# Tile-by-tile start-up: the first batch's input load, layer-norm statistics and transposes done one row tile at a time

A Trainium2 kernel in raw Bass, reviewed for correctness before it was run.

## The reference

~~~python
import numpy as np
import jax
import jax.numpy as jnp
def _softmax(x, axis=-1):
    return jax.nn.softmax(x, axis=axis)
def _gelu(x):
    return jax.nn.gelu(x, approximate=True)
def _silu(x):
    return jax.nn.silu(x)
def _sigmoid(x):
    return jax.nn.sigmoid(x)
def _layernorm(x, axis=-1, eps=1e-05):
    m = jnp.mean(x, axis=axis, keepdims=True)
    v = jnp.var(x, axis=axis, keepdims=True)
    return (x - m) / jnp.sqrt(v + eps)
def _scatter_add(tgt, idx, src, axis=0):
    return tgt.at[idx].add(src)
def _segment_sum(src, seg, n):
    return jax.ops.segment_sum(src, seg, n)
kernel_name = 'mk_sandwich_d1_jaxref_r4_ffcc90'
def setup_inputs(seed: int=0):
    np.random.seed(seed)
    _w = jnp.asarray
    def _L0_attn_setup():
        import jax, jax.numpy as jnp
        import numpy as np
        DIM = 512
        N_HEADS = 32
        N_KV_HEADS = 8
        HEAD_DIM = 64
        REPEATS = N_HEADS // N_KV_HEADS
        SLIDING_WINDOW = 256
        EPS = 1e-06
        B, T = (2, 512)
        def _alibi_slopes(n):
            r = 2.0 ** (-8.0 / n)
            return jnp.asarray([r ** i for i in range(n)], dtype=jnp.float32)
        def _rms_norm(x, w, eps):
            var = jnp.mean(x * x, axis=-1, keepdims=True)
            return x * jax.lax.rsqrt(var + eps) * w
        key = jax.random.key(seed)
        ks = jax.random.split(key, 6)
        s = 0.02
        return {'x': jax.random.normal(ks[0], (B, T, DIM), jnp.float32), 'wq': jax.random.normal(ks[1], (N_HEADS * HEAD_DIM, DIM), jnp.float32) * s, 'wk': jax.random.normal(ks[2], (N_KV_HEADS * HEAD_DIM, DIM), jnp.float32) * s, 'wv': jax.random.normal(ks[3], (N_KV_HEADS * HEAD_DIM, DIM), jnp.float32) * s, 'wo': jax.random.normal(ks[4], (DIM, N_HEADS * HEAD_DIM), jnp.float32) * s, 'q_norm_w': jnp.ones((N_HEADS * HEAD_DIM,), jnp.float32), 'k_norm_w': jnp.ones((N_KV_HEADS * HEAD_DIM,), jnp.float32)}
    _L0_attn_in = _L0_attn_setup()
    def _L0_ffn_setup():
        import jax, jax.numpy as jnp
        import numpy as np
        HIDDEN = 512
        INTER = 1408
        B, S = (2, 512)
        def _ternary(key, shape):
            return jax.random.randint(key, shape, -1, 2).astype(jnp.float32)
        key = jax.random.key(seed)
        ks = jax.random.split(key, 7)
        x = jax.random.normal(ks[0], (B, S, HIDDEN), dtype=jnp.float32)
        gate_w = _ternary(ks[1], (INTER, HIDDEN))
        up_w = _ternary(ks[2], (INTER, HIDDEN))
        down_w = _ternary(ks[3], (HIDDEN, INTER))
        gate_s = jax.random.uniform(ks[4], (INTER,), minval=0.01, maxval=0.1, dtype=jnp.float32)
        up_s = jax.random.uniform(ks[5], (INTER,), minval=0.01, maxval=0.1, dtype=jnp.float32)
        down_s = jax.random.uniform(ks[6], (HIDDEN,), minval=0.01, maxval=0.1, dtype=jnp.float32)
        return {'x': x, 'gate_w': gate_w, 'up_w': up_w, 'down_w': down_w, 'gate_s': gate_s, 'up_s': up_s, 'down_s': down_s}
    _L0_ffn_in = _L0_ffn_setup()
    _d = {'L0_attn_x': _L0_attn_in['x'], 'L0_attn_wq': _L0_attn_in['wq'], 'L0_attn_wk': _L0_attn_in['wk'], 'L0_attn_wv': _L0_attn_in['wv'], 'L0_attn_wo': _L0_attn_in['wo'], 'L0_attn_q_norm_w': _L0_attn_in['q_norm_w'], 'L0_attn_k_norm_w': _L0_attn_in['k_norm_w'], 'L0_ffn_gate_w': _L0_ffn_in['gate_w'], 'L0_ffn_up_w': _L0_ffn_in['up_w'], 'L0_ffn_down_w': _L0_ffn_in['down_w'], 'L0_ffn_gate_s': _L0_ffn_in['gate_s'], 'L0_ffn_up_s': _L0_ffn_in['up_s'], 'L0_ffn_down_s': _L0_ffn_in['down_s']}
    _x0 = _d['L0_attn_x']
    _d['L0_attn_x'] = jax.random.normal(jax.random.fold_in(jax.random.key(seed), 1), (4, 512, 512), dtype=_x0.dtype)
    del _x0
    return _d
def reference(L0_attn_x, L0_attn_wq, L0_attn_wk, L0_attn_wv, L0_attn_wo, L0_attn_q_norm_w, L0_attn_k_norm_w, L0_ffn_gate_w, L0_ffn_up_w, L0_ffn_down_w, L0_ffn_gate_s, L0_ffn_up_s, L0_ffn_down_s):
    def _L0_attn_ref(x, wq, wk, wv, wo, q_norm_w, k_norm_w):
        import jax, jax.numpy as jnp
        import numpy as np
        DIM = 512
        N_HEADS = 32
        N_KV_HEADS = 8
        HEAD_DIM = 64
        REPEATS = N_HEADS // N_KV_HEADS
        SLIDING_WINDOW = 256
        EPS = 1e-06
        B, T = (2, 512)
        def _alibi_slopes(n):
            r = 2.0 ** (-8.0 / n)
            return jnp.asarray([r ** i for i in range(n)], dtype=jnp.float32)
        def _rms_norm(x, w, eps):
            var = jnp.mean(x * x, axis=-1, keepdims=True)
            return x * jax.lax.rsqrt(var + eps) * w
        bsz, seqlen, _ = x.shape
        xq = _rms_norm(x @ wq.T, q_norm_w, EPS)
        xk = _rms_norm(x @ wk.T, k_norm_w, EPS)
        xv = x @ wv.T
        xq = xq.reshape(bsz, seqlen, N_HEADS, HEAD_DIM).transpose(0, 2, 1, 3)
        xk = xk.reshape(bsz, seqlen, N_KV_HEADS, HEAD_DIM).transpose(0, 2, 1, 3)
        xv = xv.reshape(bsz, seqlen, N_KV_HEADS, HEAD_DIM).transpose(0, 2, 1, 3)
        xk = jnp.repeat(xk, REPEATS, axis=1)
        xv = jnp.repeat(xv, REPEATS, axis=1)
        pos = jnp.arange(seqlen)
        dist = pos[None, :] - pos[:, None]
        slopes = _alibi_slopes(N_HEADS)
        alibi = slopes[:, None, None] * dist.astype(jnp.float32)
        allowed = (dist <= 0) & (dist >= -SLIDING_WINDOW)
        bias = jnp.where(allowed[None], alibi, -jnp.inf)
        scale = 1.0 / jnp.sqrt(jnp.asarray(HEAD_DIM, jnp.float32))
        scores = jnp.einsum('bhtd,bhsd->bhts', xq, xk) * scale + bias[None]
        attn = jax.nn.softmax(scores, axis=-1)
        out = jnp.einsum('bhts,bhsd->bhtd', attn, xv)
        out = out.transpose(0, 2, 1, 3).reshape(bsz, seqlen, N_HEADS * HEAD_DIM)
        return out @ wo.T
    def _L0_ffn_ref(x, gate_w, up_w, down_w, gate_s, up_s, down_s):
        import jax, jax.numpy as jnp
        import numpy as np
        HIDDEN = 512
        INTER = 1408
        B, S = (2, 512)
        def _ternary(key, shape):
            return jax.random.randint(key, shape, -1, 2).astype(jnp.float32)
        b, s, h = x.shape
        xf = x.reshape(b * s, h)
        g = jnp.einsum('th,ih->ti', xf, gate_w) * gate_s
        u = jnp.einsum('th,ih->ti', xf, up_w) * up_s
        hdn = jax.nn.silu(g) * u
        out = jnp.einsum('ti,hi->th', hdn, down_w) * down_s
        return out.reshape(b, s, -1)
    x = L0_attn_x
    x = x + _layernorm(_L0_attn_ref(_layernorm(x, axis=-1), L0_attn_wq, L0_attn_wk, L0_attn_wv, L0_attn_wo, L0_attn_q_norm_w, L0_attn_k_norm_w), axis=-1)
    x = x + _layernorm(_L0_ffn_ref(_layernorm(x, axis=-1), L0_ffn_gate_w, L0_ffn_up_w, L0_ffn_down_w, L0_ffn_gate_s, L0_ffn_up_s, L0_ffn_down_s), axis=-1)
    return x
_drawn_inputs = setup_inputs
def setup_inputs(seed=0):
    import zlib
    import numpy as np
    out = dict(_drawn_inputs(seed))
    spreads = {'L0_attn_q_norm_w': (1.0, 0.2), 'L0_attn_k_norm_w': (1.0, 0.2)}
    factors = {}
    for name, (base, spread) in spreads.items():
        noise = np.random.default_rng([zlib.crc32(name.encode()), seed]).standard_normal(out[name].shape)
        drawn = base * np.exp(spread * noise) if base else spread * noise
        out[name] = jnp.asarray(drawn.astype(out[name].dtype))
    for name, factor in factors.items():
        out[name] = (out[name] * factor).astype(out[name].dtype)
    return out
~~~

## The kernel before

This version passed the check below.

Parts that the change does not touch are left out, as marked.

~~~python
from contextlib import ExitStack
import concourse.bass as bass
import numpy as np
from concourse import mybir
F32 = mybir.dt.float32
F32R = mybir.dt.float32r
F16 = mybir.dt.float16
ACT = mybir.ActivationFunctionType
ALU = mybir.AluOpType
P = 128
B, T, D = 4, 512, 512
H, G, HD = 32, 8, 64
REP = H // G
WINDOW = 256
INTER = 1408
KC = D // P
TT = T // P
QC, KVC = H * HD // P, G * HD // P
WQKV = (H + 2 * G) * HD
NB = WINDOW // P + 1
WIN = NB * P
IC = INTER // P
RMS_EPS, LN_EPS = 1e-6, 1e-5
BIG = 1e30
VSCALE = 1024.0
NGEMM = QC + KVC + TT
NSQ = QC + KVC - 2
TAIL_BANKS = (6, 4)
QK_RING = 4
LATE = 6
WBLOCKS = WQKV // T
WEIGHTS_DUE = (1, 5, 9, 13, QC + 2)
UNITS = 2 * TT * REP
LAG = TT + 1
STEP = 6
START = 2
LAGS = {"split": 3, "scores": 0, "transpose": 2, "exps": 0, "invert_sums": 1, "weigh": 4, "take": 5}
OF_FOUR_HEADS = ("invert_sums", "take")
DRAIN = max(LAGS.values())
RING = 4
PIECE = 3
DMA = 16
RATIO = 2.0 ** (-8.0 / H)
TINY = 1e-30
CONSTANTS = 6
def projection_schedule():
    order, norms, late = [], iter(range(LATE)), iter(range(LATE, QC + KVC))
    for n in range(NGEMM):
# ... lines 49 to 54 left out
        if n == QC + KVC + 1:
            order.append(("root", 1))
    return order
def feed_forward_pieces():
    return [(kind, c, min(PIECE, IC - c)) for c in range(0, IC, PIECE) for kind in ("gate", "up", "down")]
SCHEDULE = projection_schedule()
PIECES = feed_forward_pieces()
# ... lines 62 to 72 left out
def due(n, u):
    for stage, lag in LAGS.items():
        nn, uu = (n, u - lag) if u >= lag else (n - 1, UNITS + u - lag)
        if uu < UNITS and not (isinstance(nn, int) and nn < 0) and (stage not in OF_FOUR_HEADS or uu % REP == REP - 1):
            yield stage, nn, uu
def at_least(eng, sem, value):
    if isinstance(value, int) and value <= 0:
        return
    eng.wait_ge(sem, value)
def part_products(a_hi, a_lo, b_hi, b_lo):
    return ((a_hi, b_hi), (a_lo, b_hi), (a_hi, b_lo))
def window(i):
    first = max(0, i - NB + 1)
    return first, i - first + 1, (first - i + NB - 1) * P
def qk_stores(b, f):
    return DMA * ((QC + KVC) // QK_RING * b + f // QK_RING)
def sandwich_layer(nc, x, wqT, wkT, wvT, woT, q_norm, k_norm, gateT, upT, downT, gate_s, up_s, down_s, out):
    x_t = x.rearrange("b (i p) d -> b p i d", p=P)
    out_t = out.rearrange("b (i p) d -> b p i d", p=P)
    x_flat = x.rearrange("b (i p) d -> (b i) p d", p=P)
    q_scr = nc.dram_tensor("q_scr", [B * H, HD, 2, T], F32, kind="Internal").ap()
    k_scr = nc.dram_tensor("k_scr", [B * G, HD, 2, T], F32, kind="Internal").ap()
    v_scr = nc.dram_tensor("v_scr", [B * G, P, TT, 2 * HD], F16, kind="Internal").ap()
    o_scr = nc.dram_tensor("o_scr", [B * TT, TT, P, 2 * REP * HD], F32, kind="Internal").ap()
    vn_scr = nc.dram_tensor("vn_scr", [P, G * HD], F32, kind="Internal").ap()
    z_scr = nc.dram_tensor("z_scr", [B * TT, P, D], F32, kind="Internal").ap()
    with ExitStack() as ctx:
        def sb(scope, name, shape, dt=F32):
            return scope.enter_context(nc.sbuf_tensor(name, shape, dt))
        def sem(name):
            return ctx.enter_context(nc.semaphore(name))
        def sems(names):
            return [sem(name) for name in names.split()]
        bank = [ctx.enter_context(nc.psum_tensor(f"bank{i}", [P, 512], F32)) for i in range(8)]
        ident = sb(ctx, "ident", [P, P])
        ones = sb(ctx, "ones", [P, P])
        stats = sb(ctx, "stats", [P, TT, 6])
        moments = sb(ctx, "moments", [P, TT, 2])
        var_eps = sb(ctx, "var_eps", [P, TT])
        rstd = sb(ctx, "rstd", [P, TT])
        minus_half = sb(ctx, "minus_half", [P, TT])
# ... lines 114 to 118 left out
        with ExitStack() as s1:
# ... lines 120 to 122 left out
            xT_lo = sb(s1, "xT_lo", [P, KC, T], F32R)
            x_in = sb(s1, "x_in", [P, TT, D])
            raw = sb(s1, "raw", [P, QC + KVC, T])
            square = sb(s1, "square", [P, 2, T])
# ... lines 127 to 160 left out
        with ExitStack() as s4:
# ... lines 162 to 182 left out
            z_res = sb(s4, "z_res", [P, TT, D])
        const_ready, x_loaded, norm_loaded, norm_ready, vn_stored = sems(
            "const_ready x_loaded norm_loaded norm_ready vn_stored")
        w_loaded = sems("w_loaded0 w_loaded1")
        w_hi_ready, w_ready, v_squared, v_norm_psum, v_norm_ready, v_inv_ready, v_scaled = sems(
            "w_hi_ready w_ready v_squared v_norm_psum v_norm_ready v_inv_ready v_scaled")
        ln_stats, ln_moments, ln_var, ln_rstd, ln_done = sems("ln_stats ln_moments ln_var ln_rstd ln_done")
        xT_psum, xT_hi_ready, xT_ready, gemm_done = sems("xT_psum xT_hi_ready xT_ready gemm_done")
        raw_ready, sq_ready, acc_ready, ssq_psum, root_ready, inv_ready = sems(
            "raw_ready sq_ready acc_ready ssq_psum root_ready inv_ready")
# ... lines 193 to 203 left out
        y_stats, y_moments, y_var, y_rstd, y_normed, z_ready, z_stored = sems(
            "y_stats y_moments y_var y_rstd y_normed z_ready z_stored")
        lo_ready, lo_counted, lo_summed = sems("lo_ready lo_counted lo_summed")
        f_loaded = sems("f_loaded0 f_loaded1")
        f_hi_ready, f_ready, scales_loaded, z_loaded, z_stats, z_moments, z_var, z_rstd, z_normed = sems(
            "f_hi_ready f_ready scales_loaded z_loaded z_stats z_moments z_var z_rstd z_normed")
        zT_psum, zT_hi_ready, zT_ready, gu_psum, silu_ready, hid_ready, h_hi_ready, h_ready = sems(
            "zT_psum zT_hi_ready zT_ready gu_psum silu_ready hid_ready h_hi_ready h_ready")
        down_done, ys_ready, f_stats, f_moments, f_var, f_rstd, f_normed, f_sum, res_loaded, out_stored = sems(
            "down_done ys_ready f_stats f_moments f_var f_rstd f_normed f_sum res_loaded out_stored")
        def piece(j):
            kind, at, size = PIECES[j]
            if kind == "down":
                src = f_stage[:, j % 2, 0:size * D].rearrange("p (c d) -> p c d", c=size)
                return (src, *(dn[at // PIECE][:, part] for part in range(2)))
            src = f_stage[:, j % 2, 0:KC * P * size].rearrange("p (k n) -> p k n", k=KC)
            g = ("gate", "up").index(kind)
            return (src, *(gu[at // PIECE][:, part, :, g] for part in range(2)))
        block = ctx.enter_context(nc.Block())
        def hold(eng):
            eng.sem_inc(held, 1)
        @block.sync
        def _(sp):
            w_src = [wqT[:, T * j:T * j + T] for j in range(H * HD // T)] + [wkT, wvT]
            def load_weights(j):
                at_least(sp, w_ready, j - 1)
                sp.dma_start(w_stage[:, j % 2], w_src[j].rearrange("(k p) n -> p k n", p=P)).then_inc(w_loaded[j % 2], DMA)
            sp.dma_start(x_in[:], x_t[0]).then_inc(x_loaded, DMA)
            load_weights(0)
            sp.dma_start(qn_raw[:], q_norm).then_inc(norm_loaded, DMA)
            sp.dma_start(norm_w[:, QC:], k_norm).then_inc(norm_loaded, DMA)
            for j in range(1, WBLOCKS):
                load_weights(j)
            def project(b, last=False):
                if not last:
                    sp.wait_ge(xT_psum, KC * b + KC)
                    sp.dma_start(x_in[:], x_t[bass.ds(b + 1, 1)].rearrange("a p i d -> p (a i) d")).then_inc(x_loaded, DMA)
                for kind, n in SCHEDULE:
                    if kind == "gemm" and n == QC + 1 and isinstance(b, int) and b == 0:
                        sp.wait_ge(v_norm_ready, 1)
                        sp.dma_start(vn_scr, raw[:, QC + KVC - 1]).then_inc(vn_stored, DMA)
                    if kind == "gemm" and n == NGEMM - 1:
                        sp.wait_ge(v_ready, TT * b + TT)
                        sp.dma_start(v_scr[bass.ds(b * G, G)].rearrange("g p i n -> p g (i n)"),
                                     v_out[:].rearrange("p g i t d -> p g (i t d)")).then_inc(v_stored, DMA)
                    if kind == "root" and n == 0 and last:
                        stage1_stored(b)
                        sp.wait_ge(vn_stored, DMA)
                        sp.wait_ge(gemm_done, NGEMM * b + QC)
                        load_heads(0, 0)
                        load_heads(0, 1)
                    if kind == "norm":
                        store_qk(b, n)
                    if kind == "late norm" and not (isinstance(b, int) and b == 0):
                        store_qk(b - 1, n)
            def store_qk(b, f):
# ... lines 260 to 300 left out
            def attend(n, tile=None, wo=False):
# ... lines 302 to 314 left out
                if tile is not None:
                    t = TT * tile[0] + tile[1]
                    if not isinstance(t, int):
                        store_z(t - 1)
                    load_residual(t)
# ... lines 320 to 387 left out
        def _(pool):
            nc.gpsimd.memset(ident[:], 0.0).then_inc(const_ready, 1)
            nc.gpsimd.memset(ones[:], 1.0).then_inc(const_ready, 1)
            nc.gpsimd.memset(minus_half[:], -0.5).then_inc(const_ready, 1)
            nc.gpsimd.memset(eps_rms[:], RMS_EPS).then_inc(const_ready, 1)
            nc.gpsimd.memset(eps_tiny[:], TINY).then_inc(const_ready, 1)
            pool.wait_ge(const_ready, 5)
            nc.gpsimd.affine_select(out=ident[:], in_=ident[:], compare_op=ALU.not_equal, fill=1.0, base=0,
                                    pattern=[[-1, P]], channel_multiplier=1).then_inc(const_ready, 1)
            def inverse_root(count, var_ready, value, done):
                pool.wait_ge(var_ready, value)
                nc.gpsimd.tensor_tensor(out=rstd[:, 0:count], in0=var_eps[:, 0:count], in1=minus_half[:, 0:count],
                                        op=ALU.pow).then_inc(done, 1)
            inverse_root(TT, ln_var, 1, ln_rstd)
            nc.gpsimd.iota(dist[:], pattern=[[-1, WIN]], base=WINDOW, channel_multiplier=1,
                           allow_small_or_imprecise_dtypes=True).then_inc(dist_ready, 1)
# ... lines 404 to 412 left out
            with pool.Fori(1, B) as b:
                inverse_root(TT, ln_var, b + 1, ln_rstd)
            def make_bias(n, q, s):
                at_least(pool, u_ready, UNITS * (n - 1) + UNITS // 2 * (s + 1))
# ... lines 417 to 448 left out
            def attend(n, q, tile=None, wo=False):
# ... lines 450 to 452 left out
                for i in range(TT):
                    finish_o(n, q, 0, i)
                    if wo and i in (1, 2):
                        split_wo(n - 1, i - 1)
                    if i == 0 and tile is not None and not (isinstance(tile, int) and tile == 0):
                        add_residual(tile - 1)
                make_bias(n + 1, q + 1, 0)
# ... lines 460 to 504 left out
        def _(act):
            act.wait_ge(const_ready, CONSTANTS)
            nc.scalar.activation(warm[:], ones[:, 0:1], ACT.Sqrt)
            def round_xT(b):
                at_least(act, gemm_done, NGEMM * b)
                for kc in range(KC):
                    act.wait_ge(xT_psum, KC * b + kc + 1)
                    nc.scalar.activation(xT_hi[:, kc], bank[4 + kc][:], ACT.Copy).then_inc(xT_hi_ready, 1)
            def norm(b, f):
# ... lines 514 to 534 left out
            def project(b, last=False):
                first = isinstance(b, int) and b == 0
                for kind, n in SCHEDULE:
                    if kind == "norm":
# ... lines 539 to 608 left out
            def attend(n, tile=None):
                for u in range(UNITS):
                    unit_work(n, u)
                    if isinstance(n, int) and n == 0 and u + LATE < QC + KVC:
                        norm(B - 1, u + LATE)
                    m, at = divmod(u - START - 1, STEP)
# ... lines 615 to 639 left out
            def feed_forward(m, last=False):
                for c in range(IC):
                    C = IC * m + c
                    act.wait_ge(gu_psum, 2 * C + 1)
                    at_least(act, hid_ready, C)
                    nc.scalar.activation(silu[:], bank[2 * (c % 2)][:], ACT.Silu, scale=gate_sc[:, c:c + 1]).then_inc(silu_ready, 1)
                    act.wait_ge(hid_ready, C + 1)
                    at_least(act, down_done, C - 1 + (c == 0))
                    nc.scalar.activation(h_hi[:, c % 2], hid[:], ACT.Copy).then_inc(h_hi_ready, 1)
                    if isinstance(m, int) and m == 0 and c + 3 < len(PIECES):
                        if c == 0:
                            act.wait_ge(z_stored, DMA * B * TT)
                        round_piece(c + 3)
                if not last:
                    round_zT(m + 1)
            feed_forward(0)
            with act.Fori(1, B - 1) as m:
                feed_forward(m)
            feed_forward(B - 1, last=True)
        @block.vector
        def _(dve):
            def layer_stats(k, loaded, value, tiles, stats_ready, moments_ready, var_ready):
                count = len(tiles)
                dve.wait_ge(loaded, value)
                for i, tile in enumerate(tiles):
                    nc.vector.bn_stats(stats[:, i], tile).then_inc(stats_ready, 1)
                for i in range(count):
                    dve.wait_ge(stats_ready, count * k + i + 1)
                    hold(dve)
                    nc.vector.bn_aggr(moments[:, i], stats[:, i]).then_inc(moments_ready, 1)
                dve.wait_ge(moments_ready, count * k + count)
                nc.vector.tensor_scalar_add(var_eps[:, 0:count], moments[:, 0:count, 1], LN_EPS).then_inc(var_ready, 1)
            def layer_norm(k, dst, src, i, rstd_ready, normed):
                dve.wait_ge(rstd_ready, k + 1)
                nc.vector.tensor_scalar(dst, src, moments[:, i, 0:1], rstd[:, i:i + 1], ALU.subtract, ALU.mult).then_inc(normed, 1)
            def stats_x(b):
                layer_stats(b, x_loaded, DMA * (b + 1), [x_in[:, i] for i in range(TT)], ln_stats, ln_moments, ln_var)
            def norm_x(b):
                for i in range(TT):
                    layer_norm(b, x_in[:, i], x_in[:, i], i, ln_rstd, ln_done)
            def split_xT(b):
                for kc in range(KC):
                    dve.wait_ge(xT_hi_ready, KC * b + kc + 1)
                    nc.vector.tensor_tensor(xT_lo[:, kc], bank[4 + kc][:], xT_hi[:, kc].bitcast(F32), ALU.subtract).then_inc(xT_ready, 1)
            def split_weights(j):
                dve.wait_ge(w_hi_ready, j + 1)
                nc.vector.tensor_tensor(w_lo[:, j], w_stage[:, j % 2], w_hi[:, j].bitcast(F32), ALU.subtract).then_inc(w_ready, 1)
            def scale_v():
                dve.wait_ge(w_loaded[1], DMA * WBLOCKS // 2)
                dve.wait_ge(v_norm_ready, 1)
                nc.vector.reciprocal(inv_rms[:, 1], raw[:, QC + KVC - 1]).then_inc(v_inv_ready, 1)
                dve.wait_ge(v_inv_ready, 1)
                nc.vector.tensor_tensor(w_stage[:, 1], w_stage[:, 1], inv_rms[:, 1:2].broadcast_to([P, KC, T]), ALU.mult).then_inc(v_scaled, 1)
            def split_raw(b, f):
                dve.wait_ge(qk_hi_ready, (QC + KVC) * b + f + 1)
                nc.vector.tensor_tensor(qk[:, f % QK_RING, 1], raw[:, f], qk[:, f % QK_RING, 0].bitcast(F32), ALU.subtract).then_inc(qk_ready, 1)
            def norm(b, f):
                dve.wait_ge(inv_ready, 2 * b + f // QC + 1)
                nc.vector.scalar_tensor_tensor(raw[:, f], raw[:, f], norm_w[:, f:f + 1], inv_rms[:, f // QC],
                                               ALU.mult, ALU.mult).then_inc(scaled, 1)
                if f:
                    split_raw(b, f - 1)
                if f == QC + KVC - 1:
                    split_raw(b, f)
            def project(b, last=False):
                first = isinstance(b, int) and b == 0
                for kind, n in SCHEDULE:
                    if kind == "norm":
                        norm(b, n)
                    elif kind == "late norm":
                        if not first:
                            norm(b - 1, n)
                    elif kind == "root":
                        dve.wait_ge(root_ready, 2 * b + n + 1)
                        nc.vector.reciprocal(inv_rms[:, n], inv_rms[:, n]).then_inc(inv_ready, 1)
                    elif n < QC + KVC:
                        if first and n == QC + 1:
                            scale_v()
                        if first and n in WEIGHTS_DUE:
                            split_weights(WEIGHTS_DUE.index(n) + 1)
                        if not last and n == QC - 4:
                            stats_x(b + 1)
                        if n not in (0, QC):
                            m = n - 1 - n // QC
                            dve.wait_ge(sq_ready, (QC + KVC) * b + n + 1)
                            at_least(dve, acc_ready, NSQ * b + m)
                            nc.vector.tensor_tensor(sum_sq[:, n // QC], sum_sq[:, n // QC], square[:, m % 2], ALU.add).then_inc(acc_ready, 1)
                    else:
                        if n == QC + KVC and not last:
                            norm_x(b + 1)
                        if n == NGEMM - 1 and not last:
                            split_xT(b + 1)
                        dve.wait_ge(v_hi_ready, TT * b + n - QC - KVC + 1)
                        i = n - QC - KVC
                        nc.vector.tensor_tensor(v_out[:, :, i, 1], bank[n % 4][:].rearrange("p (g d) -> p g d", g=G), v_out[:, :, i, 0],
                                                ALU.subtract).then_inc(v_ready, 1)
            stats_x(0)
            split_weights(0)
            norm_x(0)
            dve.wait_ge(norm_loaded, 2 * DMA)
            nc.vector.tensor_scalar_mul(norm_w[:, 0:QC], qn_raw[:], -HD ** -0.5).then_inc(norm_ready, 1)
            split_xT(0)
            dve.wait_ge(norm_ready, 1)
            project(0)
            with dve.Fori(1, B - 1) as b:
                project(b)
            project(B - 1, last=True)
            def add_bias(n, u):
                A, i = UNITS * n + u, u // REP % TT
                _, tiles, at = window(i)
                w = P * tiles
                if u % (UNITS // 2) == 0:
                    dve.wait_ge(bias_ready, 2 * n + 2 * u // UNITS + 1)
                dve.wait_ge(s_psum, A + 1)
                at_least(dve, p_ready, A - RING + 1)
                hold(dve)
                nc.vector.tensor_tensor_reduce(out=u_sb[:, u % RING, 0:w], in0=bank[u % 2][:, 0:w],
                                               in1=bias[:, 2 * u // UNITS, u % REP, at:at + w], scale=1.0, scalar=BIG,
                                               op0=ALU.add, op1=ALU.min, accum_out=low[:, u % RING:u % RING + 1]).then_inc(u_ready, 1)
            def split_pT(n, u):
                w = P * window(u // REP % TT)[1]
                dve.wait_ge(pT_hi_ready, UNITS * n + u + 1)
                nc.vector.tensor_tensor(pT_lo[:, u % RING, 0:w], bank[2 + u % 2][:, 0:w], pT_hi[:, u % RING, 0:w],
                                        ALU.subtract).then_inc(pT_ready, 1)
            def invert_sums(n, u):
                a = 2 * TT * n + u // REP
                dve.wait_ge(p_ready, UNITS * n + u + 1)
                at_least(dve, o_mid_ready, a - 1)
                nc.vector.reciprocal(inv_sum[:, u // REP % 2], p_sum[:, u // REP % TT]).then_inc(inv_sum_ready, 1)
            def take_values(n, u):
                a = 2 * TT * n + u // REP
                dve.wait_ge(pv_done, UNITS * n + u + 1)
                at_least(dve, o_mid_ready, a - 1)
                nc.vector.tensor_copy(o_raw[:, u // REP % 2].rearrange("p r d -> p (r d)"),
                                      bank[4 + u // REP % 2][:, 0:REP * HD]).then_inc(o_raw_ready, 1)
            def split_oT(t, m, banks=(6,)):
                dve.wait_ge(oT_hi_ready, 4 * t + m + 1)
                nc.vector.tensor_tensor(oT_lo[:, m % 2].rearrange("p c n -> p (c n)"), bank[banks[m % len(banks)]][:],
                                        oT_hi[:, m % 2].rearrange("p c n -> p (c n)").bitcast(F32), ALU.subtract).then_inc(oT_ready, 1)
            def stats_y(t, acc):
                layer_stats(t, oT_used, 4 * t + 4, [acc[:]], y_stats, y_moments, y_var)
            def norm_y(t, acc):
                at_least(dve, z_ready, t)
# ... lines 783 to 788 left out
            def attend(n, tile=None):
                for u in range(UNITS):
                    unit_work(n, u)
                    if isinstance(n, int) and n == 0 and u + LATE < QC + KVC:
                        norm(B - 1, u + LATE)
                    m, at = divmod(u - START - 2, STEP)
                    if tile is not None and m in range(4) and at == 0:
                        split_oT(tile, m)
                    if u == START and tile is not None and not (isinstance(tile, int) and tile == 0):
                        norm_y(tile - 1, bank[7])
                if tile is not None:
# ... lines 800 to 803 left out
            def stats_z(m):
                layer_stats(m, z_loaded, DMA * (m + 1), [z_in[:, i] for i in range(TT)], z_stats, z_moments, z_var)
            def norm_z(m):
                for i in range(TT):
                    layer_norm(m, z_in[:, i], z_in[:, i], i, z_rstd, z_normed)
            def split_zT(m):
                for kc in range(KC):
                    dve.wait_ge(zT_hi_ready, KC * m + kc + 1)
                    nc.vector.tensor_tensor(zT_lo[:, kc], bank[kc][:], zT_hi[:, kc].bitcast(F32), ALU.subtract).then_inc(zT_ready, 1)
            def split_piece(j):
                src, hi, lo = piece(j)
                dve.wait_ge(f_hi_ready, j + 1)
                nc.vector.tensor_tensor(lo, src, hi.bitcast(F32), ALU.subtract).then_inc(lo_ready, 1)
                dve.wait_ge(lo_ready, j + 1)
                nc.vector.tensor_scalar(src, lo.bitcast(F32), 0.0, 0.0, ALU.not_equal, ALU.add,
                                        accum_out=lo_counts[:, j:j + 1]).then_inc(f_ready, 1)
                if j == len(PIECES) - 1:
                    dve.wait_ge(f_ready, j + 1)
                    nc.vector.tensor_reduce(lo_count[:], lo_counts[:], mybir.AxisListType.X, ALU.add).then_inc(lo_counted, 1)
            def finish_tile(k):
                t, acc, acc_before = B * TT - LAG + k, bank[5 + 2 * (k % 2)], bank[7 - 2 * (k % 2)]
# ... lines 825 to 840 left out
            def feed_forward(m, last=False):
                first = isinstance(m, int) and m == 0
                for c in range(IC):
                    C = IC * m + c
# ... lines 845 to 848 left out
                    dve.wait_ge(gu_psum, 2 * C + 2)
                    dve.wait_ge(silu_ready, C + 1)
                    at_least(dve, h_ready, C)
                    nc.vector.scalar_tensor_tensor(hid[:], bank[2 * (c % 2) + 1][:], up_sc[:, c:c + 1], silu[:],
                                                   ALU.mult, ALU.mult).then_inc(hid_ready, 1)
                    dve.wait_ge(h_hi_ready, C + 1)
                    nc.vector.tensor_tensor(h_lo[:, c % 2], hid[:], h_hi[:, c % 2].bitcast(F32), ALU.subtract).then_inc(h_ready, 1)
                    if first and c + 3 < len(PIECES):
                        split_piece(c + 3)
                if not last:
                    split_zT(m + 1)
                dve.wait_ge(down_done, IC * (m + 1))
                at_least(dve, out_stored, DMA * m)
                for i in range(TT):
                    nc.vector.tensor_tensor(y_s[:, i], bank[4 + i][:], down_sc[:], ALU.mult).then_inc(ys_ready, 1)
                layer_stats(m, ys_ready, TT * (m + 1), [y_s[:, i] for i in range(TT)], f_stats, f_moments, f_var)
                for i in range(TT):
                    layer_norm(m, y_s[:, i], y_s[:, i], i, f_rstd, f_normed)
            dve.wait_ge(scales_loaded, 3 * DMA)
            feed_forward(0)
            with dve.Fori(1, B - 1) as m:
                feed_forward(m)
            feed_forward(B - 1, last=True)
        @block.tensor
        def _(pe):
            pe.wait_ge(const_ready, CONSTANTS)
            def transpose_x(b):
                pe.wait_ge(ln_done, TT * b + TT)
                at_least(pe, root_ready, 2 * b)
                for kc in range(KC):
                    for i in range(TT):
                        last = nc.tensor.transpose(bank[4 + kc][:, P * i:P * i + P], x_in[:, i, P * kc:P * kc + P], ident[:])
                    last.then_inc(xT_psum, 1)
            def sum_squares(b, n):
                pe.wait_ge(acc_ready, NSQ * b + (NSQ if n else QC - 1))
                pe.wait_ge(sq_ready, (QC + KVC) * b + (QC + KVC if n else QC))
                at_least(pe, root_ready, 2 * (b - 1) + n + 1)
                if n and isinstance(b, int) and b == 0:
                    pe.wait_ge(v_norm_ready, 1)
                nc.tensor.matmul(bank[6 + n][:], ones[:], sum_sq[:, n], start=True, stop=True).then_inc(ssq_psum, 1)
            def project(b, last=False):
                first = isinstance(b, int) and b == 0
                for n in range(NGEMM):
                    if first and n == QC:
                        for kc in range(KC):
                            pe.wait_ge(v_squared, kc + 1)
                            mm = nc.tensor.matmul(bank[7][:], ones[:], raw[:, QC + kc], start=(kc == 0), stop=(kc == KC - 1))
                        mm.then_inc(v_norm_psum, 1)
                    if first and n % 4 == 0:
                        pe.wait_ge(w_ready, n // 4 + 1)
                    if n < 4:
                        at_least(pe, v_ready, TT * (b - 1) + n + 1)
                    else:
                        pe.wait_ge(sq_ready, (QC + KVC) * b + n - 4 + 1)
                    if n == NGEMM - 1 and not last:
                        transpose_x(b + 1)
                    for kc in range(KC):
# ... lines 906 to 914 left out
                        for k, (lhs, rhs) in enumerate(parts):
                            mm = nc.tensor.matmul(bank[n % 4][:], lhs, rhs, start=(kc == 0 and k == 0), stop=(kc == KC - 1 and k == 2))
                    mm.then_inc(gemm_done, 1)
                    if n == QC + 1:
                        sum_squares(b, 0)
# ... lines 920 to 926 left out
            def scores(n, u):
# ... lines 928 to 933 left out
                for part in range(2):
                    mm = nc.tensor.matmul(bank[u % 2][:, 0:w], q_st[:, s, r, P * i:P * i + P],
                                          k_st[:, s, part, P * key:P * key + w], start=(part == 0), stop=(part == 1))
                mm.then_inc(s_psum, 1)
            def transpose_p(n, u):
                A, tiles = UNITS * n + u, window(u // REP % TT)[1]
                pe.wait_ge(p_ready, A + 1)
                at_least(pe, pT_ready, A - 1)
                for j in range(tiles):
                    mm = nc.tensor.transpose(bank[2 + u % 2][:, P * j:P * j + P], p_sb[:, u % RING, P * j:P * j + P], ident[:])
                mm.then_inc(pT_psum, 1)
            def weigh_values(n, u):
                A, s, r, ring = UNITS * n + u, 2 * u // UNITS, u % REP, u % RING
# ... lines 947 to 953 left out
                for j in range(tiles):
                    hi, lo = pT_hi[:, ring, P * j:P * j + P], pT_lo[:, ring, P * j:P * j + P]
                    v_hi, v_lo = v_st[:, s, key + j, 0:HD], v_st[:, s, key + j, HD:2 * HD]
                    nc.tensor.matmul(acc, hi, v_hi, start=(j == 0), stop=False, skip_group_check=True)
                    nc.tensor.matmul(acc, hi, v_lo, start=False, stop=False, skip_group_check=True)
                    mm = nc.tensor.matmul(acc, lo, v_hi, start=False, stop=(j == tiles - 1), skip_group_check=True)
                mm.then_inc(pv_done, 1)
            def transpose_o(t, m, banks=(6,)):
                if m == 0:
                    pe.wait_ge(tile_loaded, DMA * (t + 1))
                at_least(pe, oT_ready, 4 * t + m + 1 - len(banks))
                for c in range(4):
                    mm = nc.tensor.transpose(bank[banks[m % len(banks)]][:, P * c:P * c + P], o_in[:, m, P * c:P * c + P], ident[:])
                mm.then_inc(oT_psum, 1)
            def project_o(t, m, products, acc):
                for j in products:
# ... lines 970 to 973 left out
                    lhs, rhs = part_products(oT_hi[:, m % 2, c], oT_lo[:, m % 2, c], wo_hi[:, chunk], wo_lo[:, chunk])[k]
                    mm = nc.tensor.matmul(acc[:], lhs, rhs, start=(chunk == 0 and k == 0), stop=(chunk == QC - 1 and k == 2))
                    if j == 11:
                        mm.then_inc(oT_used, 1)
            def unit_work(n, u):
                for stage, nn, uu in due(n, u):
# ... lines 980 to 982 left out
            def attend(n, tile=None):
                for u in range(UNITS):
                    unit_work(n, u)
                    if tile is not None:
# ... lines 987 to 990 left out
                        if m in range(4):
                            if m == 0 and at == 0:
                                at_least(pe, y_normed, tile)
                                if isinstance(tile, int):
                                    pe.wait_ge(wo_ready, QC)
                            project_o(tile, m, (2 * at, 2 * at + 1), bank[7])
# ... lines 997 to 1008 left out
            def transpose_z(m):
                pe.wait_ge(z_normed, TT * m + TT)
                for kc in range(KC):
                    at_least(pe, hid_ready, IC * m if kc < 2 else IC * m - 1)
                    for i in range(TT):
                        mm = nc.tensor.transpose(bank[kc][:, P * i:P * i + P], z_in[:, i, P * kc:P * kc + P], ident[:])
                    mm.then_inc(zT_psum, 1)
            finish_tile(B * TT - LAG, bank[5])
            transpose_z(0)
# ... lines 1018 to 1020 left out
            def products(lhs, rhs, exact):
                return [p for k, p in enumerate(part_products(*lhs, *rhs)) if k != {"lhs": 1, "rhs": 2}.get(exact)]
            def accumulate(acc, products, first, last):
                for k, (lhs, rhs) in enumerate(products):
                    mm = nc.tensor.matmul(acc, lhs, rhs, start=(first and k == 0), stop=(last and k == len(products) - 1))
                return mm
            def gate_and_up(m, c, exact):
                C = IC * m + c
                for g in range(2):
                    if c:
                        at_least(pe, hid_ready, C - 1)
                    for kc in range(KC):
                        if c == 0 and g == 0:
                            pe.wait_ge(zT_ready, KC * m + KC)
                        w = [gu[c // PIECE][:, part, kc, g, P * (c % PIECE):P * (c % PIECE) + P] for part in range(2)]
                        mm = accumulate(bank[2 * (c % 2) + g][:], products(w, (zT_hi[:, kc], zT_lo[:, kc]), "lhs" if exact else None),
                                        kc == 0, kc == KC - 1)
                    mm.then_inc(gu_psum, 1)
            def down(m, c, exact):
                if isinstance(m, int) and m == 0 and c % PIECE == 0:
                    pe.wait_ge(f_ready, c + 3)
                    if c == 0:
                        pe.wait_ge(y_normed, B * TT)
                pe.wait_ge(h_ready, IC * m + c + 1)
                for i in range(TT):
# ... lines 1046 to 1048 left out
                    w = [dn[c // PIECE][:, part, c % PIECE] for part in range(2)]
                    mm = accumulate(bank[4 + i][:], products(h, w, "rhs" if exact else None), c == 0, c == IC - 1)
                mm.then_inc(down_done, 1)
            def feed_forward(m, last=False, exact=False):
                for c in range(IC):
                    if isinstance(m, int) and m == 0 and c % PIECE == 0:
                        pe.wait_ge(f_ready, c + 2)
                    gate_and_up(m, c, exact)
# ... lines 1057 to 1074 left out
def kernel(L0_attn_x, L0_attn_wq, L0_attn_wk, L0_attn_wv, L0_attn_wo, L0_attn_q_norm_w, L0_attn_k_norm_w,
# ... lines 1076 to 1078 left out
    def columns(a):
        return a.reshape(-1, P).T
    arrays = {
        "x": L0_attn_x, "wqT": np.transpose(L0_attn_wq), "wkT": np.transpose(L0_attn_wk),
# ... lines 1083 to 1088 left out
    args = {name: nc.dram_tensor(name, a.shape, mybir.dt.from_np(a.dtype), kind="ExternalInput").ap() for name, a in arrays.items()}
    out = nc.dram_tensor("out", (B, T, D), F32, kind="ExternalOutput").ap()
# ... lines 1091 to 1094 left out
~~~

## The change

The start of the kernel waits for one large load of `x_in` before any statistics can begin. The change splits that load into `TT` DMAs of one row tile each, and lets VectorE run `bn_stats` and `bn_aggr` on each tile as it arrives. VectorE then normalises before it splits the first weight block, and TensorE transposes each normalised tile as soon as `ln_done` counts it. Later batches keep the single load, with their `x_loaded` targets shifted by the extra DMAs.

~~~diff
--- before.py
+++ after.py
@@ -227,9 +227,10 @@
             w_src = [wqT[:, T * j:T * j + T] for j in range(H * HD // T)] + [wkT, wvT]
             def load_weights(j):
                 at_least(sp, w_ready, j - 1)
                 sp.dma_start(w_stage[:, j % 2], w_src[j].rearrange("(k p) n -> p k n", p=P)).then_inc(w_loaded[j % 2], DMA)
-            sp.dma_start(x_in[:], x_t[0]).then_inc(x_loaded, DMA)
+            for i in range(TT):
+                sp.dma_start(x_in[:, i], x_t[0, :, i]).then_inc(x_loaded, DMA)
             load_weights(0)
             sp.dma_start(qn_raw[:], q_norm).then_inc(norm_loaded, DMA)
             sp.dma_start(norm_w[:, QC:], k_norm).then_inc(norm_loaded, DMA)
             for j in range(1, WBLOCKS):
@@ -668,13 +669,24 @@
                     hold(dve)
                     nc.vector.bn_aggr(moments[:, i], stats[:, i]).then_inc(moments_ready, 1)
                 dve.wait_ge(moments_ready, count * k + count)
                 nc.vector.tensor_scalar_add(var_eps[:, 0:count], moments[:, 0:count, 1], LN_EPS).then_inc(var_ready, 1)
+            def first_stats():
+                for i in range(TT):
+                    dve.wait_ge(x_loaded, DMA * (i + 1))
+                    nc.vector.bn_stats(stats[:, i], x_in[:, i]).then_inc(ln_stats, 1)
+                    if i:
+                        dve.wait_ge(ln_stats, i)
+                        nc.vector.bn_aggr(moments[:, i - 1], stats[:, i - 1]).then_inc(ln_moments, 1)
+                dve.wait_ge(ln_stats, TT)
+                nc.vector.bn_aggr(moments[:, TT - 1], stats[:, TT - 1]).then_inc(ln_moments, 1)
+                dve.wait_ge(ln_moments, TT)
+                nc.vector.tensor_scalar_add(var_eps[:], moments[:, :, 1], LN_EPS).then_inc(ln_var, 1)
             def layer_norm(k, dst, src, i, rstd_ready, normed):
                 dve.wait_ge(rstd_ready, k + 1)
                 nc.vector.tensor_scalar(dst, src, moments[:, i, 0:1], rstd[:, i:i + 1], ALU.subtract, ALU.mult).then_inc(normed, 1)
             def stats_x(b):
-                layer_stats(b, x_loaded, DMA * (b + 1), [x_in[:, i] for i in range(TT)], ln_stats, ln_moments, ln_var)
+                layer_stats(b, x_loaded, DMA * (TT + b), [x_in[:, i] for i in range(TT)], ln_stats, ln_moments, ln_var)
             def norm_x(b):
                 for i in range(TT):
                     layer_norm(b, x_in[:, i], x_in[:, i], i, ln_rstd, ln_done)
             def split_xT(b):
@@ -732,11 +744,11 @@
                         dve.wait_ge(v_hi_ready, TT * b + n - QC - KVC + 1)
                         i = n - QC - KVC
                         nc.vector.tensor_tensor(v_out[:, :, i, 1], bank[n % 4][:].rearrange("p (g d) -> p g d", g=G), v_out[:, :, i, 0],
                                                 ALU.subtract).then_inc(v_ready, 1)
-            stats_x(0)
+            first_stats()
+            norm_x(0)
             split_weights(0)
-            norm_x(0)
             dve.wait_ge(norm_loaded, 2 * DMA)
             nc.vector.tensor_scalar_mul(norm_w[:, 0:QC], qn_raw[:], -HD ** -0.5).then_inc(norm_ready, 1)
             split_xT(0)
             dve.wait_ge(norm_ready, 1)
@@ -872,8 +884,16 @@
         @block.tensor
         def _(pe):
             pe.wait_ge(const_ready, CONSTANTS)
             def transpose_x(b):
+                if isinstance(b, int) and b == 0:
+                    for i in range(TT):
+                        pe.wait_ge(ln_done, i + 1)
+                        for kc in range(KC):
+                            mm = nc.tensor.transpose(bank[4 + kc][:, P * i:P * i + P], x_in[:, i, P * kc:P * kc + P], ident[:])
+                            if i == TT - 1:
+                                mm.then_inc(xT_psum, 1)
+                    return
                 pe.wait_ge(ln_done, TT * b + TT)
                 at_least(pe, root_ready, 2 * b)
                 for kc in range(KC):
                     for i in range(TT):
~~~

## The check

The check is the build for the chip, then a run in the instruction-level simulator with its race detector on. The run must end, and the outputs must be finite and agree with the reference within bounds. The ways it can end:

A. it passes
B. a data race: two accesses to the same memory (SBUF, PSUM or DRAM) that nothing orders, a PSUM bank conflict among them
C. a semaphore race: a wait that different increments can meet, or an increment or clear that is not ordered with a wait and can change what the wait sees
D. deadlock or hang: instructions wait on each other for ever, whether the build finds the cycle, the simulator stops, or the run times out
E. NaN or inf turns up in an output or on the way
F. wrong values: finite, but they differ from the reference by more than the check allows
G. a read of memory that was never written or still holds another tile's data, or an access out of bounds
H. the build refuses the kernel: no space, an operand or instruction that the hardware rules do not allow, or a check of the builder such as low-precision accumulation
I. the chip stops the program with an error

## The review, before the run

**`x_loaded`, first batch (least trusted).** SP now issues four DMAs with nothing between them: `sp.dma_start(x_in[:, i], x_t[0, :, i]).then_inc(x_loaded, DMA)`. All four raise one semaphore and can be in flight together. VectorE waits on partial totals: `dve.wait_ge(x_loaded, DMA * (i + 1))`, that is 16, 32, 48 and 64.

Only 64 names a unique state. The Trainium skill's DMA page says that a DMA's 16 is a sum of separate completions by up to 16 engines. It adds that DMAs from one issuing engine do not complete in FIFO order, and that two in flight on one semaphore can fill each other's count.

With 128 partitions each DMA spreads over 16 engines. Twelve completions from tile 0 and four from tile 1 already make 16. `bn_stats(stats[:, 0], x_in[:, 0])` may then start while four engines' share of tile 0 is missing. The same holds at 32 and 48. Nothing else orders those reads after their own DMA.

The old code had one DMA here and waited for its full 16. Elsewhere the kernel avoids this pattern. Weight blocks use `w_loaded[j % 2]`, and feed-forward pieces have `f_loaded0 f_loaded1`. `norm_loaded` and `scales_loaded` are shared, but are awaited only at their full totals, `2 * DMA` and `3 * DMA`. A race detector should object to a wait that several unordered increments can meet. It might name the resulting read of `x_in` instead.

**`x_loaded`, later batches.** Four DMAs come first, then one per batch. `DMA * (TT + b)` gives 80, 96 and 112 for b = 1, 2, 3, which are the full totals. Each reload follows `sp.wait_ge(xT_psum, KC * b + KC)`, so only one is in flight. Safe.

**`ln_stats`, `ln_moments`, `ln_var`.** `first_stats` raises them by 4, 4 and 1, as `layer_stats` did for k = 0. The later targets `count * k + i + 1` still fit. `bn_aggr` of tile i-1 waits for `ln_stats >= i`, and VectorE alone raises that in order. `var_eps` waits for `ln_moments >= TT`. Safe.

**Missing `hold(dve)`.** `layer_stats` puts `hold(dve)` before `bn_aggr`; `first_stats` does not. The wait itself is still there, so the order is kept. A build rule that needs the hold is not visible. Small risk.

**Order on VectorE.** `norm_x(0)` now precedes `split_weights(0)`. It needs `ln_rstd`, which Pool gives after `ln_var >= 1` and its constants. Neither depends on `w_ready`. SP's third weight load waits for `w_ready >= 1`, and the `x_in` and norm loads are issued before it. No cycle is seen.

**TensorE transposes.** `pe.wait_ge(ln_done, i + 1)` matches the in-order `layer_norm` increments, and tile i is not written again until the reload. Interleaving `bank[4 + kc]` writes disjoint columns, and no transpose accumulates. `xT_psum` rises once per `kc` on the last tile, after that bank's earlier slices, so `round_xT` reads complete banks. The total stays 4. The skipped `at_least(pe, root_ready, 2 * b)` is empty at b = 0.

**Reload of `x_in`.** The fourth `xT_psum` increment is on the last transpose, so all reads are over. Safe.

**Shapes and numerics.** `x_t[0, :, i]` and `x_in[:, i]` are both [128, 512]. `var_eps[:]` covers the same `TT` columns as before. The arithmetic is unchanged once the data has landed. Safe.

**Build.** `TT + b` needs integer-plus-expression in the loop. The existing expressions use similar arithmetic, so this is a small risk.

The one suspicion that no line closes is the shared semaphore with partial waits.

A 13%, B 9%, C 70%, D 2%, E 1%, F 1%, G 1%, H 2%, I 1%

Forecast: C.

## The result

The version failed with a semaphore race.

~~~text
SemaphoreRace: DVE (I-5112) waits for semaphore $101 x_loaded >= 16, which can be met by SP (I-52) (incremented it to 16) and also by SP (I-55) (incremented it to 64): on hardware the wait may pass after either.
~~~

## The repair

A later version passed the same check. Against the failing version:

~~~diff
--- before.py
+++ after.py
@@ -177,19 +177,19 @@
             h_lo = sb(s4, "h_lo", [P, 2, T], F32R)
             for at in range(PIECE, IC, PIECE):
                 size = min(PIECE, IC - at)
                 gu.append(sb(s4, f"gu{at // PIECE}", [P, 2, KC, 2, size * P], F32R))
                 dn.append(sb(s4, f"dn{at // PIECE}", [P, 2, size, D], F32R))
             y_s = sb(s4, "y_s", [P, TT, D])
             z_res = sb(s4, "z_res", [P, TT, D])
         const_ready, x_loaded, norm_loaded, norm_ready, vn_stored = sems(
             "const_ready x_loaded norm_loaded norm_ready vn_stored")
-        w_loaded = sems("w_loaded0 w_loaded1")
+        w_loaded, tile_in = sems("w_loaded0 w_loaded1"), sems("tile_in0 tile_in1 tile_in2 tile_in3")
         w_hi_ready, w_ready, v_squared, v_norm_psum, v_norm_ready, v_inv_ready, v_scaled = sems(
             "w_hi_ready w_ready v_squared v_norm_psum v_norm_ready v_inv_ready v_scaled")
         ln_stats, ln_moments, ln_var, ln_rstd, ln_done = sems("ln_stats ln_moments ln_var ln_rstd ln_done")
         xT_psum, xT_hi_ready, xT_ready, gemm_done = sems("xT_psum xT_hi_ready xT_ready gemm_done")
         raw_ready, sq_ready, acc_ready, ssq_psum, root_ready, inv_ready = sems(
             "raw_ready sq_ready acc_ready ssq_psum root_ready inv_ready")
         scaled, qk_hi_ready, qk_ready, v_hi_ready, v_ready = sems("scaled qk_hi_ready qk_ready v_hi_ready v_ready")
         qk_stored, v_stored = sems("qk_stored0 qk_stored1 qk_stored2 qk_stored3"), sem("v_stored")
         held = sem("held")
@@ -223,19 +223,19 @@
         def hold(eng):
             eng.sem_inc(held, 1)
         @block.sync
         def _(sp):
             w_src = [wqT[:, T * j:T * j + T] for j in range(H * HD // T)] + [wkT, wvT]
             def load_weights(j):
                 at_least(sp, w_ready, j - 1)
                 sp.dma_start(w_stage[:, j % 2], w_src[j].rearrange("(k p) n -> p k n", p=P)).then_inc(w_loaded[j % 2], DMA)
             for i in range(TT):
-                sp.dma_start(x_in[:, i], x_t[0, :, i]).then_inc(x_loaded, DMA)
+                sp.dma_start(x_in[:, i], x_t[0, :, i]).then_inc(tile_in[i], DMA)
             load_weights(0)
             sp.dma_start(qn_raw[:], q_norm).then_inc(norm_loaded, DMA)
             sp.dma_start(norm_w[:, QC:], k_norm).then_inc(norm_loaded, DMA)
             for j in range(1, WBLOCKS):
                 load_weights(j)
             def project(b, last=False):
                 if not last:
                     sp.wait_ge(xT_psum, KC * b + KC)
                     sp.dma_start(x_in[:], x_t[bass.ds(b + 1, 1)].rearrange("a p i d -> p (a i) d")).then_inc(x_loaded, DMA)
@@ -666,32 +666,32 @@
                     nc.vector.bn_stats(stats[:, i], tile).then_inc(stats_ready, 1)
                 for i in range(count):
                     dve.wait_ge(stats_ready, count * k + i + 1)
                     hold(dve)
                     nc.vector.bn_aggr(moments[:, i], stats[:, i]).then_inc(moments_ready, 1)
                 dve.wait_ge(moments_ready, count * k + count)
                 nc.vector.tensor_scalar_add(var_eps[:, 0:count], moments[:, 0:count, 1], LN_EPS).then_inc(var_ready, 1)
             def first_stats():
                 for i in range(TT):
-                    dve.wait_ge(x_loaded, DMA * (i + 1))
+                    dve.wait_ge(tile_in[i], DMA)
                     nc.vector.bn_stats(stats[:, i], x_in[:, i]).then_inc(ln_stats, 1)
                     if i:
                         dve.wait_ge(ln_stats, i)
                         nc.vector.bn_aggr(moments[:, i - 1], stats[:, i - 1]).then_inc(ln_moments, 1)
                 dve.wait_ge(ln_stats, TT)
                 nc.vector.bn_aggr(moments[:, TT - 1], stats[:, TT - 1]).then_inc(ln_moments, 1)
                 dve.wait_ge(ln_moments, TT)
                 nc.vector.tensor_scalar_add(var_eps[:], moments[:, :, 1], LN_EPS).then_inc(ln_var, 1)
             def layer_norm(k, dst, src, i, rstd_ready, normed):
                 dve.wait_ge(rstd_ready, k + 1)
                 nc.vector.tensor_scalar(dst, src, moments[:, i, 0:1], rstd[:, i:i + 1], ALU.subtract, ALU.mult).then_inc(normed, 1)
             def stats_x(b):
-                layer_stats(b, x_loaded, DMA * (TT + b), [x_in[:, i] for i in range(TT)], ln_stats, ln_moments, ln_var)
+                layer_stats(b, x_loaded, DMA * b, [x_in[:, i] for i in range(TT)], ln_stats, ln_moments, ln_var)
             def norm_x(b):
                 for i in range(TT):
                     layer_norm(b, x_in[:, i], x_in[:, i], i, ln_rstd, ln_done)
             def split_xT(b):
                 for kc in range(KC):
                     dve.wait_ge(xT_hi_ready, KC * b + kc + 1)
                     nc.vector.tensor_tensor(xT_lo[:, kc], bank[4 + kc][:], xT_hi[:, kc].bitcast(F32), ALU.subtract).then_inc(xT_ready, 1)
             def split_weights(j):
                 dve.wait_ge(w_hi_ready, j + 1)
~~~

## Which parts matter

Each of these was run through the same check:

- only the part of the repair at lines 186 to 186 (from `w_loaded = sems("w_loaded0 w_loaded1")`) of the failing version: failed with a semaphore race, as before
- only the part of the repair at lines 688 to 688 (from `layer_stats(b, x_loaded, DMA * (TT + b), [x_in[:, i] for i in range(TT`) of the failing version: failed with a semaphore race, as before
- the repair without its part at lines 232 to 232 (from `sp.dma_start(x_in[:, i], x_t[0, :, i]).then_inc(x_loaded, DMA)`) of the failing version: deadlocked ("DeadlockException: Deadlock detected! / simulate(): machine quiescent with 73 timeline(s) still parked — deadlock: /   core 0 I-1199: parked on SemWait { wait: SyncWait { sync_type: semaphore, id: 120, ant_name: Some("ln_var"), wait_mode: sem_ge_imm, wait_value: Some(1), wait_reg: None }, receive_overhead_ns: 35 }")
- the repair without its part at lines 675 to 675 (from `dve.wait_ge(x_loaded, DMA * (i + 1))`) of the failing version: deadlocked ("DeadlockException: Deadlock detected! / simulate(): machine quiescent with 73 timeline(s) still parked — deadlock: /   core 0 I-1199: parked on SemWait { wait: SyncWait { sync_type: semaphore, id: 120, ant_name: Some("ln_var"), wait_mode: sem_ge_imm, wait_value: Some(1), wait_reg: None }, receive_overhead_ns: 35 }")
- the repair without its part at lines 688 to 688 (from `layer_stats(b, x_loaded, DMA * (TT + b), [x_in[:, i] for i in range(TT`) of the failing version: deadlocked ("DeadlockException: Deadlock detected! / simulate(): machine quiescent with 38 timeline(s) still parked — deadlock: /   core 0 I-1266: parked on SemWait { wait: SyncWait { sync_type: semaphore, id: 120, ant_name: Some("ln_var"), wait_mode: sem_ge_reg, wait_value: None, wait_reg: Some("Pool_tmp_1263") }, receive_overhead_ns: 35 }")

## Why

The fault is the pairing of one semaphore with several loads in flight and waits on its partial totals.

SP issues the loads with nothing between them: `sp.dma_start(x_in[:, i], x_t[0, :, i]).then_inc(x_loaded, DMA)`, four times, so `x_loaded` climbs from 0 to 4 × 16 = 64. VectorE runs `dve.wait_ge(x_loaded, DMA * (i + 1))`, which asks for 16, 32, 48 and 64 in turn.

The wait in the message is the first one. Only the trip i = 0 of `first_stats` asks for 16; the later waits in `stats_x` ask for `DMA * (TT + b)`, which is 80 at b = 1. The message says that SP (I-52) can meet it by bringing the count to 16, and that SP (I-55) can also meet it, having brought the count to 64. The value 64 must come from one of these four loads, because the reload of `x_in` sits behind `sp.wait_ge(xT_psum, KC * b + KC)`. Nothing orders the four completions among themselves, so a count of 16 does not say which tile has landed. The read that follows, `bn_stats(stats[:, 0], x_in[:, 0])`, needs tile 0 in particular.

The repair gives each tile load its own semaphore, `tile_in[i]`, and the wait becomes `dve.wait_ge(tile_in[i], DMA)`. Only one DMA raises each, once, so 16 means that this tile is complete. That is a cure: the wait now states the condition that the read needs. `x_loaded` is left with the reloads alone, one in flight at a time, so its targets become `DMA * b`: 16, 32 and 48 for b = 1, 2, 3.

The runs of parts show that these edits belong together.

- Adding only the semaphores, or only the new `stats_x` target, leaves the race.
- Without the change at line 232, VectorE's first wait is on `tile_in[0]`, which nothing raises. Its `ln_var` increment comes later in its stream, and Pool is shown parked on `ln_var` >= 1.
- Without the change at line 675, VectorE waits for `x_loaded` >= 16 at the head of its stream, ahead of `norm_x(0)` and `split_weights(0)`. SP's first increment of `x_loaded` stands in `project`, after `load_weights(2)`, which waits for `w_ready` >= 1. That increment comes from `split_weights(0)`, so each waits for the other. Pool is again shown on `ln_var` >= 1.
- Without the change at line 688, VectorE waits in `stats_x(1)` for 80, and the batch 1 reload brings `x_loaded` only to 16. The next reload needs `xT_psum` >= 8, which needs the normalised batch 1, which VectorE makes after that wait. Pool is shown on `ln_var` with a register value, which fits its `Fori` loop.

In the deadlocks only a wait on `ln_var` is printed, which in the code shown is Pool's; the VectorE and SP positions are read from the code.

The rest of the change has nothing to do with the fault. The interleaved `bn_aggr` without `hold`, the earlier `norm_x(0)` and the tile-wise transposes are untouched by the repair, which passes.

The evidence does not settle whether the detector would also have objected to the waits of 32 and 48, or whether the simulated run ever read a tile too early.

## On a chip

Yes, it could do harm on a chip. The Trainium skill's DMA page says that DMAs on one issuing engine need not complete in order and that two in flight on one semaphore can fill each other's count, with stale partitions observed on trn2; here `bn_stats` could then compute statistics for batch 0 from rows that had not landed. No hardware run of this kernel is shown.

## The review in hindsight

The review was right, and the deciding step was to compare the waits with the number of loads in flight: "VectorE waits on partial totals", followed by "Only 64 names a unique state." It worked the first wait out with counts: twelve completions from tile 0 and four from tile 1 make 16. It then checked the same semaphore for later batches and found those targets to be full totals with one load in flight.

The tool named the wait of 16 that the review used as its first example. The review put the race in terms of single engine completions, whereas the message gives the count after whole DMA increments, 16 and 64; the cause is the same. It allowed that the detector might report the read of `x_in` instead, but the printed message is the semaphore race.

Of its other points, the missing `hold(dve)` was rated a small risk, and it found no fault in the new order on VectorE or the interleaved transposes; the repaired version passes with all three unchanged.

## What to carry to other kernels

When one large DMA is split into pieces so that work can start on each, check that each piece that is awaited separately has its own semaphore. A shared semaphore is sound for several DMAs in flight, with nothing ordering their completions among themselves, only when the wait asks for their full total; a partial total then does not say which piece has landed. When increments move to a new semaphore, change the raiser, the waiter and every later target on the old semaphore together: leaving out any of the three here turned the race into a deadlock.
